# A change to a kernel

A Trainium2 kernel in raw Bass. Each change is traced through the code before it is run; then its result is given, and at the end why.

## The inputs

The reference program's inputs, by name, type and shape:

~~~text
x: float32 [8, 256, 512]
ctx_2048: float32 [8, 256, 512]
mask_BxS2_bk0: bool [8, 256]
L0_xattn_q_w: float32 [512, 512]
L0_xattn_q_b: float32 [512]
L0_xattn_k_w: float32 [512, 512]
L0_xattn_k_b: float32 [512]
L0_xattn_v_w: float32 [512, 512]
L0_xattn_v_b: float32 [512]
L0_xattn_k_img_w: float32 [512, 512]
L0_xattn_k_img_b: float32 [512]
L0_xattn_v_img_w: float32 [512, 512]
L0_xattn_v_img_b: float32 [512]
L0_xattn_o_w: float32 [512, 512]
L0_xattn_o_b: float32 [512]
L0_xattn_norm_q_w: float32 [512]
L0_xattn_norm_k_w: float32 [512]
L0_xattn_norm_k_img_w: float32 [512]
L0_ffn_gate_weight: float32 [64, 512]
L0_ffn_w_gate: float32 [64, 512, 192]
L0_ffn_w_up: float32 [64, 512, 192]
L0_ffn_w_down: float32 [64, 192, 512]
L1_ffn_gate_w: float32 [1408, 512]
L1_ffn_up_w: float32 [1408, 512]
L1_ffn_down_w: float32 [512, 1408]
L1_ffn_gate_s: float32 [1408]
L1_ffn_up_s: float32 [1408]
L1_ffn_down_s: float32 [512]
~~~

## The kernel

This version passes the check below. Parts that the changes do not touch are left out, as marked.

~~~python
from contextlib import ExitStack
import numpy as np
import concourse.bass as bass
from concourse import mybir
F32 = mybir.dt.float32
F32R = mybir.dt.float32r
F16 = mybir.dt.float16
I32 = mybir.dt.int32
U32 = mybir.dt.uint32
U8 = mybir.dt.uint8
ALU = mybir.AluOpType
ACT = mybir.ActivationFunctionType
AX = mybir.AxisListType
P = 128
B, S, D = 8, 256, 512
T = B * S
NT = T // P
TPB = S // P
DC = D // P
NH, HD = 16, 32
HG = P // HD
E, K, I = 64, 8, 192
NBLK = T * K // P + E
GB = 4
NTAB = NBLK + 2 * GB
IB = I - P
# ... lines 27 to 32 left out
class Steps:
    def __init__(self, nc, ctx, name, names, lag=4):
        self.sem, self.names, self.lag, self.at = ctx.enter_context(nc.semaphore(name)), names, lag, 0
# ... lines 36 to 39 left out
        self.at = (self.at + 1) % len(self.names)
        ins.then_inc(self.sem, 1)
    def value(self, unit, name):
# ... lines 43 to 48 stand in the diff
    def __init__(self, nc, ctx, name, eng=None):
        self.sem, self.n, self.eng = ctx.enter_context(nc.semaphore(name)), 0, eng
    def __call__(self, ins):
        self.n += 1
        ins.then_inc(self.sem, 1)
        self.eng.wait_ge(self.sem, self.n)
def project(nc, x_in, xT_in, ctxT_in, wT_in, rows_in, X, qT, kT, V, ident, scratch, spare_row):
    LAG, TURN = 2, 3
    tiles, CBUF = range(NT), 2
    ORDER = (1, 2, 0)
    with ExitStack() as ctx:
        sb = lambda name, shape, dt=F32: ctx.enter_context(nc.sbuf_tensor(name, shape, dt))
        ps = lambda name, shape, dt=F32: ctx.enter_context(nc.psum_tensor(name, shape, dt))
        sem = lambda name: ctx.enter_context(nc.semaphore(name))
        with ExitStack() as arriving:
            raw_w, raw_c, raw_x = [arriving.enter_context(nc.sbuf_tensor(f"raw_{n}", [P, k, DC, w], F32)) for n, k, w in (("w", 3, D), ("c", CBUF, P), ("x", 1, P))]
        Wl, cl, xl = [sb(f"low_{n}", [P, k, DC, w], F32R) for n, k, w in (("w", 3, D), ("c", CBUF, P), ("x", 1, P))]
        Wh, ch, xh = [sb(f"high_{n}", [P, k, DC, w], F32R) for n, k, w in (("w", 3, D), ("c", CBUF, P), ("x", 1, P))]
        scratch = scratch[:, :, :].rearrange("p i (n d) -> p (i n) d", d=D)
        kn, qn, q_row, k_row = [scratch[:, i, :] for i in range(4)]
        two = sb("two_rows", [P, 2, D])
        v_row, w_row, o_row = two[:, 0, :], two[:, 1, :], spare_row
# ... lines 71 to 77 left out
        s_rows, s_o, s_id, s_mean_w, s_eps, s_apart = sem("p_rows"), sem("p_o"), sem("p_id"), sem("p_mean_w"), sem("p_eps"), sem("p_apart")
        s_high, s_low, s_mean, s_centred, s_qw = sem("p_w_high"), sem("p_w_low"), sem("p_mean"), sem("p_centred"), sem("p_qw")
        peK, peV, peQ = [Steps(nc, ctx, "p_pe" + n, [n]) for n in "kvq"]
        peKT, peQT = [Steps(nc, ctx, "p_pe" + n, [n]) for n in ("kT", "qT")]
# ... lines 82 to 86 left out
        actKT, actQT = Steps(nc, ctx, "p_actKT", ["kT"]), Steps(nc, ctx, "p_actQT", ["qT"])
        poolR = Steps(nc, ctx, "p_poolR", ["var", "rstd"])
        block = ctx.enter_context(nc.Block())
# ... lines 90 to 92 left out
        @block.sync
        def _(eng):
            def weights(w):
                for n in range(2):
                    half = slice(n * DC // 2, (n + 1) * DC // 2)
                    eng.dma_start(raw_w[:, w, half, :], wT_in[w][:, half, :]).then_inc(s_w[w][n], 16)
            def context(t):
                peV.wait(eng, t - CBUF, "v")
                eng.dma_start(raw_c[:, t % CBUF, :, :], ctxT_in[t, :, :, :]).then_inc(s_c[t % CBUF], 16)
            def tokens(n):
# ... lines 103 to 109 left out
                eng.dma_start(x_at(n, raw_x, raw_c), xT_in[t, :, :, :]).then_inc(s_xT[t // (NT - 1)], 16)
            def residual(n):
                eng.dma_start(X[:, 4 * n:4 * n + 4, :],
                              x_in.rearrange("(n t p) d -> n p t d", p=P, t=4)[n]).then_inc(s_x[n], 16)
# ... lines 114 to 116 left out
            three = scratch[:, 1:4, :]
            eng.dma_start(three, rows_in[0:3, :].unsqueeze(0).to_broadcast([P, 3, D])).then_inc(s_rows, 16)
            context(1)
            eng.dma_start(two[:, :, :], rows_in[3:5, :].unsqueeze(0).to_broadcast([P, 2, D])).then_inc(s_rows, 16)
            tokens(0)
            residual(0)
            eng.dma_start(o_row, rows_in[5:6, :].to_broadcast([P, D])).then_inc(s_o, 16)
# ... lines 124 to 131 left out
        @block.gpsimd
        def _(eng):
            poolR.start(eng)
            eng.memset(minus_half[:, :], -0.5).then_inc(s_eps, 1)
            eng.memset(eps[:, :], RMS_EPS).then_inc(s_eps, 1)
            eng.memset(mean_w[:, :], 1.0 / D).then_inc(s_mean_w, 1)
            eng.memset(ident[:, :], 0.0).then_inc(s_id, 1)
            eng.wait_ge(s_id, 1)
            eng.affine_select(out=ident[:, :], in_=ident[:, :], compare_op=ALU.not_equal, fill=1.0, base=0,
                              pattern=[[-1, P]], channel_multiplier=1).then_inc(s_id, 1)
            eng.wait_ge(s_eps, 2)
            eng.wait_ge(s_o, 16)
            for t in tiles:
                dveS.wait(eng, t, "mv")
                poolR.done(eng.tensor_scalar_add(rstd[:, t:t + 1], mv[:, t % 2, 1:2], LN_EPS), "var")
                poolR.wait(eng, t, "var")
                poolR.done(eng.tensor_tensor(rstd[:, t:t + 1], rstd[:, t:t + 1], minus_half[:, :], ALU.pow), "rstd")
                eng.tensor_tensor(X[:, t, :], X[:, t, :], o_row, ALU.add)
        @block.tensor
        def _(eng):
            for x in (peK, peV, peQ, peKT, peQT):
                x.start(eng)
            def products(psum, high, low, w, first, ready):
                for c in range(DC):
                    if first:
# ... lines 157 to 174 left out
            def turn_k(t):
                actK.wait(eng, t, "kn")
                actKT.wait(eng, t - 1, "kT")
                for c in range(DC):
                    m = eng.transpose(pkT[:, bass.ts(c, P)], kn[:, bass.ts(c, P)], ident[:, :])
                peKT.done(m, "kT")
            def turn_q(t):
                dveQ.wait(eng, t, "qn")
                actQT.wait(eng, t - 1, "qT")
                for c in range(DC):
                    m = eng.transpose(pqT[:, bass.ts(c, P)], qn[:, bass.ts(c, P)], ident[:, :])
                peQT.done(m, "qT")
            def mean():
                eng.wait_ge(s_mean_w, 1)
                for c in range(DC):
                    eng.wait_ge(s_w[0][c * 2 // DC], 16)
                    m = eng.matmul(pq[1][:, :], mean_w[:, :], raw_w[:, 0, c, :], start=c == 0, stop=c == DC - 1)
                m.then_inc(s_mean, 1)
                eng.wait_ge(s_id, 2)
            for s in range(NT - 1):
                k(s)
                v(s)
                if s == 0:
                    mean()
# ... lines 199 to 213 left out
        @block.scalar
        def _(eng):
# ... lines 216 to 240 left out
            def k_normed(t):
                deviation(actK, t, dveK, "kb", pk[:, :], kms)
                dveK.wait(eng, t, "kr")
                peKT.wait(eng, t - 1, "kT")
# ... lines 245 to 248 left out
                turned(actQT, t, peQT, "qT", qT, pqT, tile[t])
# ... lines 250 to 279 left out
        def _(eng):
# ... lines 281 to 310 left out
            def q_normed(t):
# ... lines 312 to 314 left out
                peQT.wait(eng, t - 1, "qT")
# ... lines 316 to 358 left out
            q_scaled(NT - 2)
            q_normed(NT - 2)
            q_scaled(NT - 1)
# ... lines 362 to 368 stand in the diff
    ACT_HEAD = 2
    slots = range(SLOTS + 5)
    with ExitStack() as ctx:
# ... lines 372 to 378 stand in the diff
        pO = [ps(f"pO{j}", [P, S]) for j in range(2)]
        peS, peO = Steps(nc, ctx, "a_peS", ["S"]), Steps(nc, ctx, "a_peO", ["O"])
        peT = Steps(nc, ctx, "a_peT", ["T0", "T1"])
# ... lines 382 to 385 left out
        zero, s_zero, s_rest = sb("zero", [P, D]), ctx.enter_context(nc.semaphore("a_zero")), ctx.enter_context(nc.semaphore("a_rest"))
        s_words = ctx.enter_context(nc.semaphore("a_words"))
        HIGHS, LOWS = range(8, 8 + DC), range(12, 12 + DC)
        s_wo, s_high = ctx.enter_context(nc.semaphore("a_wo")), ctx.enter_context(nc.semaphore("a_wo_high"))
        block = ctx.enter_context(nc.Block())
        @block.sync
        def _(eng):
            eng.dma_start(Wraw[:, :, :], a["attn_wT"][3]).then_inc(s_wo, 16)
            for s in used_up:
                eng.sem_clear(s)
            rest = y_dram.rearrange("(n p) d -> n p d", p=P)[T * K // P:NBLK]
# ... lines 397 to 400 left out
            eng.dma_start(ffn_gu[:, 0:half], a["ffn_gT"].rearrange("p c f -> p (c f)")).then_inc(s_words, 16)
            eng.dma_start(ffn_gu[:, half:2 * half], a["ffn_uT"].rearrange("p c f -> p (c f)")).then_inc(s_words, 16)
            eng.dma_start(ffn_d, a["ffn_dT"].rearrange("p f d -> p (f d)")).then_inc(s_words, 16)
# ... lines 404 to 410 left out
        @block.tensor
        def _(eng):
            for x in (peS, peT, peO):
                x.start(eng)
            def scores(s):
                u, x, b, g = place_of(s)
                actE.wait(eng, s - 2, "E")
                for h in range(TPB):
                    for i in range(PAIR):
                        rows = bass.ts(x * PAIR + i, HD)
                        m = eng.matmul(pS[s % 2][:, i, h, :], qT[rows, g, b * S + h * P:b * S + (h + 1) * P], kT[rows, g, bass.ts(b, S)],
                                       start=True, stop=True)
                peS.done(m, "S")
            def turn(s):
                u, x, b, g = place_of(s)
                for i in range(PAIR):
                    poolN.wait(eng, s, f"N{i}")
# ... lines 428 to 434 stand in the diff
                actO.wait(eng, u - 2, "O")
                for j in GH:
                    turned(eng, u, j)
                for kt in range(TPB):
                    for j in GH:
                        m = eng.matmul(pO[u % 2][bass.ts(j, HD), :], V[:, b * TPB + kt, g * P + j * HD:g * P + (j + 1) * HD],
                                       probT[:, u % 2, j, kt, :], start=kt == 0, stop=kt == TPB - 1)
# ... lines 442 to 449 left out
        @block.vector
        def _(eng):
            for x in (dveM, dveR, dveT):
                x.start(eng)
            for s in slots:
                if s < SLOTS:
                    peS.wait(eng, s, "S")
                    actE.wait(eng, s - BUFS, "E")
                    dveM.done(eng.tensor_reduce(low[:, s % BUFS, :, :], pS[s % 2][:, :, :, :], axis=AX.X, op=ALU.min), "M")
                r = s - 1
                if 0 <= r < SLOTS:
                    actE.wait(eng, r, "E")
                    poolN.wait(eng, r - BUFS, "N1")
                    dveR.done(eng.reciprocal(inv[:, r % BUFS, :, :], tot[:, r % BUFS, :, :]), "R")
                c = s - TURN
                if 0 <= c < SLOTS:
                    u, x, b, g = place_of(c)
                    for i in range(PAIR):
                        j = x * PAIR + i
# ... lines 469 to 473 left out
        def _(eng):
            for x in (actE, actT, actO):
                x.start(eng)
            for s in slots:
                c = s - TURN
                if 0 <= c < SLOTS and c % PAIRS == ACT_HEAD // PAIR:
                    u, x, b, g = place_of(c)
                    peT.wait(eng, c, f"T{ACT_HEAD % PAIR}")
                    peO.wait(eng, u - 2, "O")
                    actT.done(eng.activation(probT[:, u % 2, ACT_HEAD, :, :], pT[ACT_HEAD % PAIR][:, :, :], ACT.Copy), f"T{ACT_HEAD}")
                if s < SLOTS:
                    dveM.wait(eng, s, "M")
                    peT.wait(eng, s - BUFS, f"T{PAIR - 1}")
                    dveR.wait(eng, s - BUFS, "R")
# ... lines 488 to 492 left out
                if s in HIGHS:
                    eng.wait_ge(s_wo, 16)
                    eng.activation(Wo[0][:, s - HIGHS[0], :], Wraw[:, s - HIGHS[0], :], ACT.Copy).then_inc(s_high, 1)
# ... lines 496 to 519 left out
def route(nc, a, h_dram, X, qT, Wo, L, mask16, cum16, m8, ident):
    tiles, HBUF = range(NT), 4
    THREE = ((0, 0), (0, 1), (1, 0))
    with ExitStack() as ctx:
        sb = lambda name, shape, dt=F32: ctx.enter_context(nc.sbuf_tensor(name, shape, dt))
        ps = lambda name, shape, dt=F32: ctx.enter_context(nc.psum_tensor(name, shape, dt))
        sem = lambda name: ctx.enter_context(nc.semaphore(name))
# ... lines 527 to 539 left out
        block = ctx.enter_context(nc.Block())
        @block.sync
        def _(eng):
            eng.dma_start(Wr[:, :, :], a["router_wT"]).then_inc(s_r, 16)
            for t in tiles:
                actH.wait(eng, t, "h")
                eng.dma_start(h_dram[bass.ts(t, P), :], h[:, t % HBUF, :]).then_inc(s_h[t % HBUF], 16)
# ... lines 547 to 674 left out
def place(nc, a, W, Wgu, ffn_gu, s_ffn, L, mask16, cum16, m8, slot8, w8, blk_tok, endb, blk_tab, tab_dram):
    ROUND = 1.5 * 2.0 ** 23
    with ExitStack() as ctx:
        sb = lambda name, shape, dt=F32: ctx.enter_context(nc.sbuf_tensor(name, shape, dt))
        ps = lambda name, shape, dt=F32: ctx.enter_context(nc.psum_tensor(name, shape, dt))
        sem = lambda name: ctx.enter_context(nc.semaphore(name))
        before, ones16 = sb("before", [P, P], F16), sb("ones16", [P, P], F16)
# ... lines 682 to 692 left out
        both, part = key, key[:, :, :].bitcast(I32)
# ... lines 694 to 702 left out
        block = ctx.enter_context(nc.Block())
# ... lines 704 to 759 left out
        def _(eng):
            for n in range(NWB):
                W.load(eng, n, n, W.s_landing[n])
            eng.dma_start(Wgu[:, :, :, :].rearrange("p n c f -> p (n c f)").bitcast(F32), ffn_gu).then_inc(s_ffn, 16)
# ... lines 764 to 769 left out
            eng.dma_start(blk_tab[0:1, :], tab_dram.rearrange("(o b) v -> o (b v)", o=1)).then_inc(s_tab2, 16)
# ... lines 771 to 861 left out
class ExpertWeights:
    def __init__(self, nc, ctx, both, a):
        sb = lambda name, shape, dt=F32: ctx.enter_context(nc.sbuf_tensor(name, shape, dt))
        sem = lambda name: both.enter_context(nc.semaphore(name))
# ... lines 866 to 872 left out
    def load(self, eng, n, buf, landing):
        eng.dma_start(self.raw_gu[:, bass.ds(buf * DC, DC), :], self.a["exp_gu"][n]).then_inc(landing, 16)
        eng.dma_start(self.raw_d[:, bass.ds(buf * 2, 2), :], self.a["exp_d"][n]).then_inc(landing, 16)
# ... lines 876 to 882 left out
    def high_d(self, eng, n, buf):
        eng.wait_ge(self.s_raw, n + 1)
        at = bass.ds(buf * 2, 2)
        eng.activation(self.d[0][:, at, :], self.raw_d[:, at, :], ACT.Copy).then_inc(self.s_high_d, 1)
    def low_gu(self, eng, n, buf):
        eng.wait_ge(self.s_high_gu, n + 1)
        at = bass.ds(buf * DC, DC)
        eng.tensor_tensor(self.gu[1][:, at, :], self.raw_gu[:, at, :], self.gu[0][:, at, :].bitcast(F32), ALU.subtract).then_inc(self.s_low_gu, 1)
    def low_d(self, eng, n, buf):
        eng.wait_ge(self.s_high_d, n + 1)
        at = bass.ds(buf * 2, 2)
# ... lines 894 to 900 left out
def used_groups(eng, endb):
    end = eng.value_load(endb[0:1, E - 1:E], min_val=T * K // P, max_val=NBLK)
    return eng.snap((end + GB - 1) // GB, min_val=T * K // P // GB, max_val=NBLK // GB)
def each_group(eng, begin, groups, one):
# ... lines 905 to 908 left out
    with eng.Fori(0, (NBLK // GB - least) // four) as n:
        first = eng.snap(n * four + least, min_val=least, max_val=NBLK // GB - four)
        with eng.If(first < groups):
            with eng.Fori(0, four) as j:
                i = eng.snap(first + j, min_val=least, max_val=NBLK // GB - 1)
                with eng.If(i < groups):
                    one(i)
def norm_scales(nc, ctx, name, eng, link, mv, lnp, s_var, s_root):
    link(eng.tensor_scalar_add(mv[:, :, 1], mv[:, :, 1], LN_EPS))
    eng.sem_inc(s_var, 1)
# ... lines 919 to 936 stand in the diff
        px, pg, ph, py = [[ps(f"m_{n}{i}", [P, D]) for i in range(2)] for n in ("x", "g", "h", "y")]
        s_g, s_apart = [sem(f"m_g{u}") for u in range(GB)], sem("m_apart")
        s_y, s_clear = [sem(f"m_y{u}") for u in range(2)], sem("m_clear")
        held = spares[:, :, :].rearrange("p i (n d) -> p (i n) d", d=D)
        rounds = [range(WORDS * r, min(WORDS * (r + 1), FC)) for r in range(len(WORDS_AT))]
        s_words, dveD = [sem(f"m_words{r}") for r in range(len(rounds))], Steps(nc, ctx, "m_dveD", ["words"])
        peX, peG = Steps(nc, ctx, "m_peX", ["xT"]), Steps(nc, ctx, "m_peG", ["g"])
# ... lines 944 to 949 left out
        raw_rows = [W.raw_gu[:, :, :].rearrange("p c f -> p (c f)")[:, bass.ts(n, D)] for n in range(NWB * DC * 2 * I // D)] + [W.raw_d[:, n, :] for n in range(NWB * 2)]
# ... lines 951 to 954 left out
        def entry(eng, b):
            e = eng.value_load(blk_tab[0:1, bass.ds((b + 2) * 2, 1)], min_val=0, max_val=E - 1)
            return e, eng.snap(e % NWB, min_val=0, max_val=NWB - 1)
        def begun(eng, b, most=E - NWB):
            return eng.value_load(blk_tab[0:1, bass.ds((b + 2) * 2 + 1, 1)], min_val=0, max_val=most)
        def split_next(eng, e, first, part):
            with eng.If(e > 0):
                n = e + (NWB - 1)
                peY.wait(eng, first - 1, "y")
                part(eng, n, n % NWB)
        @block.sync
        def _(eng):
            def one(b, u):
                e = begun(eng, b)
                actY.wait(eng, b, "y")
                eng.dma_start(y_dram[bass.ts(b, P), :], y[:, u % 2, :]).then_inc(s_y[u % 2], 16)
                with eng.If(e > 0):
                    with eng.If(e < E - NWB):
                        W.landed(eng, W.s_landing[NWB], e + 1)
# ... lines 974 to 989 left out
            for r, chunks in enumerate(rounds):
                if r > 0:
                    dveD.wait(eng, chunks[0] - 1, "words")
                for n, f in enumerate(chunks):
                    eng.dma_start(held[:, n, :], ffn_d[:, bass.ts(f, D)]).then_inc(s_words[r], 16)
# ... lines 995 to 1002 left out
            eng.sem_inc(s_over, 1)
        @block.gpsimd
        def _(eng):
# ... lines 1006 to 1008 left out
            def gather(i, u, half):
                if u == 0:
                    poolI.wait(eng, i, "idx")
                peX.wait(eng, (i - 1) * GB + u, "xT")
                apart(eng, s_apart)
                eng.indirect_dma_start(xg[:, u, :].bitcast(F32), None, h_dram, bass.IndirectOffsetOnAxis(ap=idx[half][:, u:u + 1], axis=0)).then_inc(s_g[u], 16)
# ... lines 1015 to 1031 left out
            with eng.Fori(0, (NBLK // GB - least) // four) as n:
                first = eng.snap(n * four + least, min_val=least, max_val=NBLK // GB - four)
# ... lines 1034 to 1039 left out
            eng.wait_ge(W.s_low_gu, E)
            eng.wait_ge(W.s_low_d, E)
            for k in early:
# ... lines 1043 to 1045 left out
                for i in firsts:
# ... lines 1047 to 1053 left out
                    eng.indirect_dma_start(raw_rows[n % len(raw_rows)], None, y_dram, bass.IndirectOffsetOnAxis(ap=slot8[:, i, k:k + 1], axis=0)).then_inc(s_early[n % AHEAD], 16)
            for u in range(GB):
                eng.wait_ge(s_g[u], (groups + 1) * 16)
        @block.tensor
        def _(eng):
            for x in (peX, peG, peH, peY):
                x.start(eng)
            def turn(b, u, n):
                eng.wait_ge(s_g[u], n * 16)
                dveX.wait(eng, b - 2, "xTl")
                for c in range(DC):
                    m = eng.transpose(px[u % 2][:, bass.ts(c, P)].bitcast(F32R), xg[:, u, bass.ts(c, P)], identr[:, :])
                peX.done(m, "xT")
            def needs(b, e):
                return [(sem, eng.snap(value)) for sem, value in ((W.s_low_gu, e + 1), (dveX.sem, dveX.value(b, "xTl")))]
            def gate_up(b, u, e, buf, needed):
# ... lines 1070 to 1072 left out
                for c in range(DC):
                    for n, (l, r) in enumerate(THREE):
                        m = eng.matmul(pg[u % 2][:, 0:2 * I], xT[l][:, u % 2, c, :], W.gu[r][:, buf * DC + c, :],
                                       start=c == 0 and n == 0, stop=c == DC - 1 and n == 2)
                peG.done(m, "g")
            def turn_hidden(b, u):
# ... lines 1079 to 1081 left out
                eng.transpose(ph[par][:, 0:P].bitcast(F32R), hid_r[:, par, 0:P], identr[:, :])
                peH.done(eng.transpose(ph[par][0:IB, P:2 * P].bitcast(F32R), hid_r[:, par, P:I], identr[:, :]), "hT")
            def down(b, u, e, buf):
                par = u % 2
                W.ready_d(eng, e)
                dveT.wait(eng, b, "hTl")
                actY.wait(eng, b - 2, "y")
                (high, low), at = W.d, buf * 2
                for n, (left, right) in enumerate(((hidTm[:, par, 0, :], high[:, at, :]), (hidTm[:, par, 0, :], low[:, at, :]),
                                                   (hidTm[:, par, 1, :], high[:, at + 1, :]), (hidTm[:, par, 1, :], low[:, at + 1, :]),
# ... lines 1092 to 1098 stand in the diff
            e, buf = entry(eng, 0)
            gate_up(0, 0, e, buf, needs(0, e))
            def one(i, u, before, following):
# ... lines 1102 to 1120 left out
            used = used_groups(eng, endb)
# ... lines 1122 to 1124 left out
        @block.vector
        def _(eng):
# ... lines 1127 to 1130 left out
            def turned(b, u):
                actX.wait(eng, b, "xTh")
                peG.wait(eng, b - 2, "g")
                dveX.done(eng.tensor_tensor(xT[1][:, u % 2, :, :], px[u % 2][:, :].rearrange("p (c n) -> p c n", c=DC),
                                            xT[0][:, u % 2, :, :].bitcast(F32), ALU.subtract), "xTl")
            def hidden(b, u):
                actS.wait(eng, b, "silu")
                peH.wait(eng, b - 2, "hT")
                dveH.done(eng.tensor_tensor(hid[:, u % 2, :], pg[u % 2][:, I:2 * I], act_g[:, u % 2, :], ALU.mult), "h")
# ... lines 1140 to 1143 left out
                dveT.done(eng.tensor_tensor(hidTl[:, par, :], ph[par][:, 0:P], hidTm[:, par, 0, :].bitcast(F32), ALU.subtract), "hTc")
                dveT.done(eng.tensor_tensor(hidTm[IB:P, par, 1, :], ph[par][0:IB, P:2 * P], hidTm[0:IB, par, 1, :].bitcast(F32), ALU.subtract), "hTl")
            all_bits = Wgu[:, :, :, :].rearrange("p n c f -> p (n c f)").bitcast(I32)
# ... lines 1147 to 1153 stand in the diff
            dveB.done(eng.memset(low_bits[:, :], 0), "bits")
            dveD.done(eng.memset(held[:, WORDS, :].bitcast(I32), 0), "words")
            eng.wait_ge(s_ffn, 16)
            turned(0, 0)
            turned(1, 1)
            W.low_gu(eng, 1, 1)
            hidden(0, 0)
            W.low_d(eng, 1, 1)
            def one(b, u, before, first):
                turned(b + 2, u + 2)
                if first and u == 0:
                    W.low_gu(eng, 2, 2)
                e = begun(eng, b - 1)
                split_next(eng, before, b - 2, W.low_d)
                split_next(eng, e, b - 1, W.low_gu)
                hidden(b + 1, u + 1)
                lows(b, u)
                if first and u == 0:
                    W.low_d(eng, 2, 2)
                return e
            def blocks(i, first):
                before = begun(eng, i * GB - 2)
                for u in range(GB):
                    before = one(i * GB + u, u, before, first)
            def bits_of(i, chunk):
                dveB.wait(eng, i - 1, "bits")
                dveB.done(eng.tensor_tensor(low_bits[:, :], low_bits[:, :], all_bits[:, bass.ts(chunk, D)], ALU.bitwise_or), "bits")
# ... lines 1181 to 1184 left out
            used = used_groups(eng, endb)
# ... lines 1186 to 1212 left out
        def _(eng):
            for x in (actX, actS, actT, actY):
                x.start(eng)
            def turned(b, u):
                peX.wait(eng, b, "xT")
# ... lines 1218 to 1233 left out
            def one(i, u, before, first):
                b = i * GB + u
                turned(b + 2, u + 2)
                if first and u == 0:
                    W.high_gu(eng, 2, 2)
                    W.high_d(eng, 2, 2)
                e = begun(eng, b - 1)
                split_next(eng, before, b - 2, W.high_d)
                split_next(eng, e, b - 1, W.high_gu)
                silu(b + 1, u + 1)
                highs(b, u)
                if not (first and u == 0):
                    out(b - 1, (u - 1) % GB, None if first and u < 3 else i * 32 + (u + 1) // 2 * 16)
# ... lines 1247 to 1249 left out
            W.high_gu(eng, 1, 1)
            W.high_d(eng, 1, 1)
            silu(0, 0)
            used = used_groups(eng, endb)
            def group(i, first):
                before = begun(eng, i * GB - 2)
                for u in range(GB):
                    before = one(i, u, before, first)
            group(0, True)
            each_group(eng, 1, used, lambda i: group(i, False))
# ... lines 1260 to 1266 stand in the diff
    ADDS = {0: 2, 1: 3, 2: 2, 3: 1, 4: 1, 8: 1}
    GATHERS = {1: 1, 2: 2, 3: 1, 4: 1, 5: 1, 6: 1, 7: 1}
    GATHERS_2, GATHERS_3 = {0: 2, 1: 2, 2: 2, 3: 1}, {4: 1, 5: 1, 6: 1, 7: 1, 8: 1, 9: 1, 10: 2}
    with ExitStack() as held_here:
        sb = lambda name, shape, dt=F32: held_here.enter_context(nc.sbuf_tensor(name, shape, dt))
        ps = lambda name, shape, dt=F32: held_here.enter_context(nc.psum_tensor(name, shape, dt))
        sem = lambda name: ctx.enter_context(nc.semaphore(name))
        Wdn = sb("ffn_d", [P, FC, D], F32R)
        hT = [sb(f"hT_{h}", [P, FC, S], F32R) for h in ("high", "low")]
        G = sb("G", [P, TPB, K, D])
        memT, mem = sb("memT_sb", [P, DC, S]), sb("mem_sb", [P, TPB, D])
# ... lines 1278 to 1289 stand in the diff
        prT = sb("mpT", [P, TPB, TPB, P])
        gs, us, ds_ = sb("gate_s", [P, FC]), sb("up_s", [P, FC]), sb("down_s", [P, D])
        gl, hid, o = sb("gl", [P, 2, S]), sb("f_hid", [P, 2, S]), sb("f_o", [P, TPB, D])
        ones, minus_half = sb("f_ones", [P, 1]), sb("minus_half", [P, TPB])
        odd_f, odd, exact = o[:, 0, :], sb("odd", [P, 1]), sb("exact", [1, 1], I32)
        px, py = [[ps(f"f_{n}{i}", [P, D]) for i in range(2)] for n in ("x", "y")]
        pgu, psc = [ps(f"f_g{i}", [P, D]) for i in range(GUB)], ps("f_sc", [P, TPB, S])
# ... lines 1297 to 1303 left out
        peC = Steps(nc, ctx, "f_peC", each("x3T", "s", "pT", "r", "x4T"))
# ... lines 1305 to 1309 left out
        actC = Steps(nc, ctx, "f_actC", each("n", "x3T", "e", "pT") + each("n4_", "x4Th"))
# ... lines 1311 to 1317 left out
        @block.sync
        def _(eng):
# ... lines 1320 to 1323 left out
            def load(b):
                eng.dma_start(mem[:, :, :], a["mem"][:, bass.ts(b, TPB), :]).then_inc(s_mem, 16)
            load_T(0)
            eng.dma_start(open8[:, :, :], a["mask"].unsqueeze(0).to_broadcast([P, B, S])).then_inc(s_m, 16)
            added.wait(eng, 0, f"k{K - 2}_{TPB - 1}")
# ... lines 1329 to 1333 left out
            added.wait(eng, 0, f"k{K - 1}_{TPB - 1}")
            apart(eng, s_apart)
            eng.dma_start(Wdn[:, :, :].rearrange("p f d -> p (f d)").bitcast(F32), ffn_d).then_inc(s_ffn, 16)
# ... lines 1337 to 1339 left out
            def one(b, more, more2, late=0):
# ... lines 1341 to 1344 left out
                for i in TI:
                    dveY.wait(eng, b, f"o{i}")
                    eng.dma_start(out[bass.ts(b * TPB + i, P), :], o[:, i, :]).then_inc(s_o[i], 16)
# ... lines 1348 to 1351 left out
        def _(eng):
# ... lines 1353 to 1355 left out
            def gather(b, which):
                for i, k in which:
# ... lines 1358 to 1361 left out
                    eng.indirect_dma_start(G[:, i, k, :], None, y_dram,
                                           bass.IndirectOffsetOnAxis(ap=slot8[:, t, k:k + 1], axis=0)).then_inc(s_g[i][k], 16)
# ... lines 1364 to 1376 left out
            eng.wait_ge(s_over, 1)
# ... lines 1378 to 1404 left out
        def _(eng):
            for x in (peC, peG, peY):
                x.start(eng)
            def turn(b, step, ready):
                for i in TI:
# ... lines 1410 to 1414 left out
                    for c in range(DC):
                        m = eng.transpose(px[i][:, bass.ts(c, P)].bitcast(F32R), xn_r[:, i, bass.ts(c, P)], identr[:, :])
                    peC.done(m, f"{step}{i}")
            def keep_clock(times):
                for n in range(times):
                    eng.matmul(py[1][:, 0:S], ident[:, :], Wgu[:, 0, 0, 0:S].bitcast(F32), start=True, stop=True)
# ... lines 1421 to 1428 left out
            def turn_probs(b):
                for i in TI:
                    actC.wait(eng, b, f"e{i}")
                    for kt in range(TPB):
                        m = eng.transpose(ppT[:, i, bass.ts(kt, P)].bitcast(F32R), pr_r[:, i, bass.ts(kt, P)], identr[:, :])
                    peC.done(m, f"pT{i}")
            def read(b):
                actC.wait(eng, b, f"pT{TPB - 1}")
                eng.wait_ge(s_mem, (b + 1) * 16)
                for i in TI:
                    for kt in range(TPB):
                        m = eng.matmul(px[i][:, :], prT[:, i, kt, :], mem[:, kt, :], start=kt == 0, stop=kt == TPB - 1)
                    peC.done(m, f"r{i}")
# ... lines 1442 to 1448 stand in the diff
            eng.wait_ge(s_odd, 1)
            eng.matmul(py[0][0:1, 0:1], odd[:, :], ones[:, :], start=True, stop=True).then_inc(s_sum, 1)
            turn_probs(0)
# ... lines 1452 to 1458 left out
            def gate_up(b, more, way, late):
                beside = {1: lambda: turn(b + 1, "x3T", "n"), 2: lambda: scores(b + 1), 4: lambda: turn_probs(b + 1), 6: lambda: read(b + 1)}
                for f in fs:
# ... lines 1462 to 1467 left out
                    for n in range(2):
                        for c in range(DC):
                            for part, x in enumerate(x4T):
                                m = eng.matmul(pgu[f % GUB][:, bass.ts(n, S)], Wgu[:, n, c, bass.ts(f, P)].bitcast(way), x[:, c, :].bitcast(way),
                                               start=c == 0 and part == 0, stop=c == DC - 1 and part == 1)
                    peG.done(m, f"g{f}")
            def down(b, more, way):
                eng.wait_ge(s_ffn, 32)
                for at, (i, f) in enumerate(downs):
# ... lines 1477 to 1482 left out
                    for part, h in enumerate(hT):
                        m = eng.matmul(py[i][:, :], h[:, f, bass.ts(i, P)].bitcast(way), Wdn[:, f, :].bitcast(way),
# ... lines 1485 to 1504 left out
        @block.vector
        def _(eng):
            for x in (dveA, dveC, dveH, dveY):
# ... lines 1508 to 1514 stand in the diff
                if k > 0:
                    dveA.wait(eng, b, f"k{k - 1}_{i}")
                eng.wait_ge(s_g[i][k], b * 16)
                dveA.done(eng.scalar_tensor_tensor(X[:, t, :], G[:, i, k, :], w8[:, t, k:k + 1], X[:, t, :], ALU.mult, ALU.add), f"k{k}_{i}")
            def moments(b, step, tag, last, written, st, m):
                for i in TI:
# ... lines 1521 to 1523 left out
                    step.done(eng.bn_stats(st[:, i, :], X[:, b * TPB + i, :]), f"st{tag}{i}")
# ... lines 1525 to 1538 left out
            def maxima(b):
# ... lines 1540 to 1544 left out
                for i in TI:
                    dveC.wait(eng, b, f"sc{i}")
                    dveC.done(eng.tensor_reduce(nmax[:, i, 0:1], score[:, i, :], axis=AX.X, op=ALU.max), f"max{i}")
# ... lines 1548 to 1595 left out
            for i in TI:
                added.wait(eng, 0, f"k{K - 1}_{i}")
# ... lines 1598 to 1645 left out
        def _(eng):
            for x in (actC, actG, actH):
                x.start(eng)
            eng.wait_ge(s_over, 1)
# ... lines 1650 to 1665 left out
            def exps(b):
                for i in TI:
                    dveC.wait(eng, b, f"nmax{i}")
                    peC.wait(eng, b - 1, f"pT{i}")
                    dveC.wait(eng, b - 1, f"inv{i}")
                    actC.done(eng.activation(pr[:, i, :], score[:, i, :], ACT.Exp, bias=nmax[:, i, 1:2], accum_out=tot[:, i:i + 1]), f"e{i}")
            def turned_probs(b):
                peC.wait(eng, b, f"pT{TPB - 1}")
# ... lines 1674 to 1678 left out
            def high_4(b):
                for i in TI:
                    peC.wait(eng, b, f"x4T{i}")
                    actC.done(eng.activation(x4T[0][:, :, bass.ts(i, P)], px[i][:, :].rearrange("p (c n) -> p c n", c=DC), ACT.Copy), f"x4Th{i}")
            def high(b, f):
                dveH.wait(eng, b, f"h{f}")
                actH.done(eng.activation(hT[0][:, f, :], hid[:, f % 2, :], ACT.Copy), f"h{f}")
# ... lines 1686 to 1688 left out
            def one(b, more, more2, late=0):
                beside = {0: turned_3, 1: exps, 3: turned_probs}
                for f in fs:
# ... lines 1692 to 1696 left out
                    actG.done(eng.activation(gl[:, f % 2, :], pgu[f % GUB][:, 0:S], ACT.Silu, scale=gs[:, f:f + 1]), f"g{f}")
# ... lines 1698 to 1710 left out
def build(nc, a, out):
    h_dram = nc.dram_tensor("h_rows", (T, D), F32).ap()
    y_dram = nc.dram_tensor("y_rows", (NBLK * P, D), F32).ap()
    tab_dram = nc.dram_tensor("block_table", (NTAB, 2), I32).ap()
# ... lines 1715 to 1721 stand in the diff
        spare = [spares[:, i, :] for i in range(2)]
        L = spare[0].rearrange("p (t e) -> p t e", t=NT)
        mask16, cum16 = [spare[1].bitcast(F16).rearrange("p (n t e) -> p n t e", n=2, t=NT)[:, n, :, :] for n in range(2)]
        low_bits = sb("low_bits", [P, D], I32)
        m8 = low_bits[:, 0:NT * K].bitcast(F32).rearrange("p (t k) -> p t k", t=NT)
        with ExitStack() as first:
# ... lines 1728 to 1734 stand in the diff
        both = ctx.enter_context(ExitStack())
        s_over = ctx.enter_context(nc.semaphore("s_over"))
        with ExitStack() as moe:
# ... lines 1738 to 1745 stand in the diff
    tok = f["ctx_2048"].reshape(NT, P, DC, P)
    mem = f["ctx_2048"].reshape(B, S, DC, P)
    down = f["L0_ffn_w_down"]
    gu = np.concatenate([f["L0_ffn_w_gate"], f["L0_ffn_w_up"]], axis=2)
    return {
        "x": f["x"].reshape(T, D),
        "xT": np.ascontiguousarray(f["x"].reshape(NT, P, DC, P).transpose(0, 3, 2, 1)),
        "ctxT": np.ascontiguousarray(tok.transpose(0, 3, 2, 1)),
        "attn_wT": np.stack([chunks(f["L0_xattn_" + n + "_w"].T) for n in ("q", "k_img", "v_img", "o")]),
        "rows": np.stack([f["L0_xattn_" + n] for n in ("norm_k_img_w", "q_b", "k_img_b", "v_img_b", "norm_q_w", "o_b")]),
        "router_wT": chunks(f["L0_ffn_gate_weight"].T),
        "exp_gu": np.ascontiguousarray(gu.reshape(E, DC, P, 2 * I).transpose(0, 2, 1, 3)),
        "exp_d": np.stack([down[:, 0:P], np.concatenate([down[:, P:I]] * 2, axis=1)], axis=2),
# ... lines 1759 to 1768 left out
def kernel(**inputs):
# ... lines 1770 to 1773 left out
    a = {n: nc.dram_tensor("in_" + n, v.shape, mybir.dt.from_np(v.dtype), kind="ExternalInput").ap() for n, v in arrays.items()}
# ... lines 1775 to 1777 left out
    return got.results[0]["out"].reshape(B, S, D)
~~~

## The check

Each version is built for the chip and then run in the instruction-level simulator with its race detector on. The run must end, and the outputs must be finite and agree with the reference within bounds. A version can fail by a data race, a semaphore race, a deadlock, NaN or inf, wrong values, a read of memory that it has not written, or a refusal by the build. The simulator fills memory that was never written with NaN and refuses most reads of bytes that still belong to an earlier tile. The race detector takes semaphore waits and drains, with what follows from them, as order. Queue order serves between TensorE's matmuls and transposes, except in the row-tile case below; on another engine it does not order a compute instruction's write after an earlier compute instruction's read, whatever the distance. It also counts as data races, when nothing orders them, two engines on one PSUM bank and 32-partition quadrant, reads included; two matmuls from different row tiles of one tiling mode into one bank and quadrant; and two Pool instructions in which different Q7 cores both read or both write the same 16 partitions, the cores being counted from each operand's start partition. A wait on an engine's compute instruction covers its earlier compute instructions. Most reads of SBUF or PSUM bytes last written under another tensor's name are refused, padding included.

## Change 1, to the kernel above

~~~diff
--- before.py
+++ after.py
@@ -43,6 +43,10 @@
         return (unit + self.lag) * len(self.names) + self.names.index(name) + 1
     def wait(self, eng, unit, name):
         eng.wait_ge(self.sem, self.value(unit, name))
+def two_names(nc, ctx, name, shape):
+    with ExitStack() as first:
+        rows = first.enter_context(nc.sbuf_tensor(name, shape, F32))
+    return rows, ctx.enter_context(nc.sbuf_tensor(name + "_r", shape, F32R))
 def apart(eng, sem):
     eng.sem_inc(sem, 1)
 class Chain:
@@ -362,7 +366,7 @@
             q_normed(NT - 1)
             v_bias(NT - 1)
     return [s_qw, s_mean, s_centred, s_high, s_low, s_mean_w, s_eps, s_id, s_o, s_rows] + [x.sem for x in (peK, peV, peQ, peKT, peQT, dveC, dveX, dveV, dveK, dveQ, dveS, actC, actX, actK, actQ, actKT, actQT, poolR)]
-def attend(nc, a, used_up, qT, kT, V, Wraw, Wo, ident, y_dram, ffn_gu, ffn_d):
+def attend(nc, a, used_up, qT, kT, V, Wraw, Wo, identr, y_dram, ffn_gu, ffn_d):
     GH, PAIR, UNITS = range(HG), 2, B * DC
     PAIRS = HG // PAIR
     SLOTS, BUFS, TURN = UNITS * PAIRS, 4, 3
@@ -372,7 +376,7 @@
         sb = lambda name, shape, dt=F32: ctx.enter_context(nc.sbuf_tensor(name, shape, dt))
         ps = lambda name, shape, dt=F32: ctx.enter_context(nc.psum_tensor(name, shape, dt))
         low, tot, inv = [sb(n, [P, BUFS, PAIR, TPB]) for n in ("low", "tot", "inv")]
-        prob = sb("prob", [P, BUFS, PAIR, TPB, S])
+        prob, prob_r = two_names(nc, ctx, "prob", [P, BUFS, PAIR, TPB, S])
         probT = sb("probT", [P, 2, HG, TPB, S])
         pS = [ps(f"pS{i}", [P, PAIR, TPB, S]) for i in range(2)]
         pT = [ps(f"pT{j}", [P, TPB, S]) for j in range(PAIR)]
@@ -428,7 +432,7 @@
                     turned(eng, (s - 1) // PAIRS, (s - 1) % PAIRS * PAIR + i)
                     for kt in range(TPB):
                         for h in range(TPB):
-                            m = eng.transpose(pT[i][:, kt, bass.ts(h, P)], prob[:, s % BUFS, i, h, bass.ts(kt, P)], ident[:, :])
+                            m = eng.transpose(pT[i][:, kt, bass.ts(h, P)].bitcast(F32R), prob_r[:, s % BUFS, i, h, bass.ts(kt, P)], identr[:, :])
                     peT.done(m, f"T{i}")
             def products(u):
                 b, g = u // DC, u % DC
@@ -919,18 +923,13 @@
     eng.wait_ge(s_root, 1)
     link(eng.reciprocal(lnp[:, :, 0], lnp[:, :, 0]))
     link(eng.scalar_tensor_tensor(lnp[:, :, 1], mv[:, :, 0], -1.0, lnp[:, :, 0], ALU.mult, ALU.mult))
-def experts(nc, block, ctx, h_dram, y_dram, W, Wgu, ffn_d, X, slot8, w8, spares, low_bits, s_ffn, s_over, blk_tok, endb, blk_tab, ident):
+def experts(nc, block, ctx, h_dram, y_dram, W, Wgu, ffn_d, X, slot8, w8, spares, low_bits, s_ffn, s_over, blk_tok, endb, blk_tab, identr):
     with ExitStack() as held_here:
         sb = lambda name, shape, dt=F32: held_here.enter_context(nc.sbuf_tensor(name, shape, dt))
         ps = lambda name, shape, dt=F32: held_here.enter_context(nc.psum_tensor(name, shape, dt))
         sem = lambda name: ctx.enter_context(nc.semaphore(name))
         idx = [sb(f"idx{n}", [P, GB], U32) for n in range(2)]
-        def two_names(name, shape):
-            with ExitStack() as first:
-                rows = first.enter_context(nc.sbuf_tensor(name, shape, F32))
-            return rows, sb(name + "_r", shape, F32R)
-        hid, hid_r = two_names("hid", [P, 2, I])
-        identr, s_identr = sb("identr", [P, P], F32R), sem("m_identr")
+        hid, hid_r = two_names(nc, held_here, "hid", [P, 2, I])
         hidTl = sb("hidTl", [P, 2, P], F32R)
         xg, xT = sb("xg", [P, GB, D], F32R), [sb(f"bxT{h}", [P, 2, DC, P], F32R) for h in "hl"]
         act_g, hidTm, y = sb("act_g", [P, 2, I]), sb("hidTm", [P, 2, 2, P], F32R), sb("y", [P, 2, D])
@@ -1092,7 +1091,6 @@
                                                    (hidTl[:, par, :], high[:, at, :]))):
                     m = eng.matmul(py[par][:, :], left, right, start=n == 0, stop=n == 4)
                 peY.done(m, "y")
-            eng.wait_ge(s_identr, 1)
             eng.wait_ge(s_clear, 1)
             turn(0, 0, 1)
             turn(1, 1, 1)
@@ -1147,7 +1145,6 @@
             for i in range(2):
                 last = eng.memset(ph[i][IB:P, P:2 * P], 0.0)
             last.then_inc(s_clear, 1)
-            eng.tensor_copy(identr[:, :], ident[:, :]).then_inc(s_identr, 1)
             poolI.wait(eng, 1, "idx")
             W.low_gu(eng, 0, 0)
             W.low_d(eng, 0, 0)
@@ -1260,7 +1257,7 @@
             last = eng.snap(used * GB - 1, min_val=T * K // P - 1, max_val=NBLK - 1)
             out(last, GB - 1, eng.snap(used * 32, min_val=T * K // P * 8, max_val=NBLK * 8))
         return dveE
-def finish(nc, block, ctx, a, out, y_dram, X, spares, spare, slot8, w8, Wgu, ffn_d, low_bits, s_ffn, s_over, added, ident):
+def finish(nc, block, ctx, a, out, y_dram, X, spares, spare, slot8, w8, Wgu, ffn_d, low_bits, s_ffn, s_over, added, ident, identr):
     TI, fs, GUB = range(TPB), range(FC), 3
     downs = [(i, f) for i in TI for f in fs]
     TURN_AT = FC + 5
@@ -1278,12 +1275,7 @@
         open8, neg, valid = sb("mask_b", [P, B, S], U8), sb("neg", [P, S]), sb("valid", [P, B])
         stats, mv, lnp = sb("n_stats", [P, TPB, 6]), sb("n_mv", [P, TPB, 2]), sb("n_lnp", [P, TPB, 2])
         stats4, mv4, lnp4 = sb("n_stats4", [P, TPB, 6]), sb("n_mv4", [P, TPB, 2]), sb("n_lnp4", [P, TPB, 2])
-        def two_names(name, shape):
-            with ExitStack() as first:
-                rows = first.enter_context(nc.sbuf_tensor(name, shape, F32))
-            return rows, sb(name + "_r", shape, F32R)
-        (xn, xn_r), (pr, pr_r) = two_names("xn", [P, TPB, D]), two_names("mp", [P, TPB, S])
-        identr, s_identr = sb("f_identr", [P, P], F32R), sem("f_identr")
+        (xn, xn_r), (pr, pr_r) = [two_names(nc, held_here, n, [P, TPB, w]) for n, w in (("xn", D), ("mp", S))]
         x3T = spare[1].rearrange("p (i c n) -> p i c n", i=TPB, c=DC)
         x4T = [sb(f"x4T_{h}", [P, DC, S], F32R) for h in ("high", "low")]
         score, nmax, tot, inv = sb("score", [P, TPB, S]), sb("nmax", [P, TPB, 2]), sb("mtot", [P, TPB]), sb("minv", [P, TPB])
@@ -1442,7 +1434,6 @@
             eng.wait_ge(s_over, 1)
             added.wait(eng, 0, f"k{K - 1}_0")
             keep_clock(6)
-            eng.wait_ge(s_identr, 1)
             turn(0, "x3T", "n")
             scores(0)
             keep_clock(3)
@@ -1508,7 +1499,6 @@
                 x.start(eng)
             link = Chain(nc, ctx, "f_link", eng)
             eng.wait_ge(s_over, 1)
-            eng.tensor_copy(identr[:, :], ident[:, :]).then_inc(s_identr, 1)
             link(eng.memset(ones[:, :], 1.0))
             def add_expert(b, i, k):
                 t = b * TPB + i
@@ -1715,7 +1705,7 @@
     ffn_gu, ffn_d = nc.dram_tensor("ffn_gu_words", (P, 2 * DC * F), F32).ap(), nc.dram_tensor("ffn_d_words", (P, FC * D), F32).ap()
     with ExitStack() as ctx:
         sb = lambda name, shape, dt=F32, ctx=ctx: ctx.enter_context(nc.sbuf_tensor(name, shape, dt))
-        X, ident = sb("X", [P, NT, D]), sb("ident", [P, P])
+        X, (ident, identr) = sb("X", [P, NT, D]), two_names(nc, ctx, "ident", [P, P])
         slot8, w8 = sb("slot8", [P, NT, K], U32), sb("w8", [P, NT, K])
         blk_tok, endb, blk_tab = sb("blk_tok", [P, NTAB], U32), sb("endb", [P, E], I32), sb("blk_tab", [1, 2 * NTAB], I32)
         spares = sb("spares", [P, 2, NT * E])
@@ -1728,7 +1718,7 @@
             qT, kT, V = sb("qT", [P, DC, T], ctx=first), sb("kT", [P, DC, T], ctx=first), sb("V", [P, NT, D], ctx=first)
             used_up = project(nc, a["x"], a["xT"], a["ctxT"], a["attn_wT"], a["rows"], X, qT, kT, V, ident, spares, low_bits[:, :].bitcast(F32))
             Wraw, Wo = sb("wo_raw", [P, DC, D], ctx=first), [sb(f"wo_{h}", [P, DC, D], F32R, ctx=first) for h in ("high", "low")]
-            attend(nc, a, used_up, qT, kT, V, Wraw, Wo, ident, y_dram, ffn_gu, ffn_d)
+            attend(nc, a, used_up, qT, kT, V, Wraw, Wo, identr, y_dram, ffn_gu, ffn_d)
             route(nc, a, h_dram, X, qT, Wo, L, mask16, cum16, m8, ident)
         Wgu = sb("ffn_gu", [P, 2, DC, F], F32R)
         s_ffn = ctx.enter_context(nc.semaphore("s_ffn"))
@@ -1738,8 +1728,8 @@
             W = ExpertWeights(nc, moe, both, a)
             place(nc, a, W, Wgu, ffn_gu, s_ffn, L, mask16, cum16, m8, slot8, w8, blk_tok, endb, blk_tab, tab_dram)
             block = both.enter_context(nc.Block())
-            added = experts(nc, block, both, h_dram, y_dram, W, Wgu, ffn_d, X, slot8, w8, spares, low_bits, s_ffn, s_over, blk_tok, endb, blk_tab, ident)
-        finish(nc, block, both, a, out, y_dram, X, spares, spare, slot8, w8, Wgu, ffn_d, low_bits, s_ffn, s_over, added, ident)
+            added = experts(nc, block, both, h_dram, y_dram, W, Wgu, ffn_d, X, slot8, w8, spares, low_bits, s_ffn, s_over, blk_tok, endb, blk_tab, identr)
+        finish(nc, block, both, a, out, y_dram, X, spares, spare, slot8, w8, Wgu, ffn_d, low_bits, s_ffn, s_over, added, ident, identr)
 def lay_out(i):
     f = {k: np.ascontiguousarray(v) for k, v in i.items()}
     chunks = lambda wT: np.ascontiguousarray(wT.reshape(-1, P, wT.shape[-1]).transpose(1, 0, 2))
~~~

### Trace

1. The diff, hunk by hunk.
- `two_names` becomes a module function taking `nc, ctx, name, shape`.
- `attend` takes `identr` for `ident`.
- `prob` becomes a pair `prob, prob_r`, [P,4,2,2,256].
- The attention transposes write `pT[i]...bitcast(F32R)` from `prob_r` and `identr`.
- `experts` takes `identr`, drops its own `identr` tensor and `m_identr`, and builds `hid` through the shared helper.
- The PE wait on `s_identr` and the DVE `tensor_copy` in `experts` go.
- `finish` gains parameter `identr`, loses `f_identr` and its semaphore, wait and copy; `xn` and `mp` use the helper.
- `build` makes `ident, identr` with `two_names` and passes them on.

2. Helper: do both names cover the same bytes? The first tensor is entered on `first`, which closes before the second is entered on `ctx`. For `ident`, `X` is evaluated first in the tuple and stays live, so `ident` sits on top of the stack, is released, and `ident_r` of the same 128*4 = 512 bytes takes that place. For `prob`, the tensors `low`, `tot` and `inv` are live below, and `prob_r` takes the released 4*2*2*256*4 = 16384 bytes. `probT` comes after `prob_r` and cannot land on it. The old local helper used `sb` bound to `held_here`; the new calls pass `held_here`, so lifetimes for `hid`, `xn` and `mp` are unchanged. In `finish` the list comprehension makes "xn" with w=D, then "mp" with w=S, the old shapes and order.

3. Is a read as `ident_r` of bytes written as `ident` refused? The writers are Pool's `memset` and `affine_select` in `project`, under `ident`. No instruction writes under `ident_r`. The rule as stated would seem to bite. The kernel itself settles how it treats such a pair: DVE writes `hid[:, u % 2, :]` and PE reads `hid_r[:, par, 0:P]`, both printed, with the same release-then-allocate construction before any write, and that version is accepted. The new pairs keep the deciding features: both names are allocated before the first write, at one address and size, and no third tensor is placed there. `ident` differs in that its write lies in an earlier block. `ident_r` is allocated in `build` before `project` and lives to the end, so no later allocation changes the owner. Some doubt stays on the cross-block case, without a printed line against it.

4. Operand rules of the new transpose. Input F32R [128 partitions, 128 columns], identity F32R [128,128], output bitcast F32R: all three types agree. The Trainium skill's PSUM page says transposes write the input dtype uncast, and that the two-slots-at-a-time behaviour concerns 1- and 2-byte elements; these are 4 bytes. Each `pT[i]` is 2*256*4 = 2048 bytes, one bank; kt and h each in 0..1 give columns 0, 128, 256, 384, ending at 512. Readers take `pT` as F32, the same bits.

5. Are the values degraded by F32R? Step 4's page fact makes the transpose a move, not an arithmetic product. The experts code corroborates it: it takes `ph[par]` minus the rounded `hidTm` as the low part, after an F32R transpose of full F32 `hid`. The product in `pO` still uses F32 `V` and F32 `probT`. So the router's input should not move.

6. Order on `prob`. Slot 0: ACT exponentiates `prob`, Pool normalises, PE waits `poolN.wait(eng, s, f"N{i}")` before the transposes, now through `prob_r`. Reuse: s=4 rewrites slot 0 after `peT.wait(eng, s - BUFS, "T1")`, i.e. unit 0. A middle trip, s=30, slot 2, waits for unit 26. SLOTS = 8*4*2 = 64, so the last is s=63, slot 3, waiting for unit 59. The waits name semaphores, not tensors, so both names are covered.

7. Order on `ident` into `attend`. PE in `project` itself waits `eng.wait_ge(s_id, 2)`, which the second Pool instruction brings, before its transposes. That is the same PE that reads `ident_r` in `attend`, in a later block. Clearing `s_id` among `used_up` does not undo that order. Nothing printed rewrites `ident` afterwards.

8. Removed wait in `experts`: did it guard anything else? It followed the DVE copy, which followed two memsets of `ph`. The last memset still carries `s_clear`, and PE still waits `s_clear` 1 before `turn(0, 0, 1)`; a wait on that memset covers the earlier one. The identity order comes from step 7. Closed.

9. Removed wait in `finish`: the copy stood after DVE's `s_over` wait, so PE's wait also implied that DVE's experts work had ended. PE still waits `s_over`, which sync increments at the end of `experts`, and `added.wait(eng, 0, "k7_0")`, a later DVE step (`dveE`). `turn(0, "x3T", "n")` additionally waits for normalised rows. First writes to `px` thus still lie behind the old PSUM readers.

10. Do shifted addresses open an alias? `experts` tensors after `hid` move down 512 bytes; in `finish` those after `mp` do too. Overlaps between the two functions change. PE, DVE, ACT and Pool have a printed `s_over` wait in `finish`, and sync issues the increment after its own experts work. Pool's `s_over` wait stands after the definition of `gather`; whether anything is issued before it is in left-out lines. Early gathers in `experts` land in `raw_rows`, inside W, which does not move. Alignment stays, 512 being a multiple of 32. Space shrinks.

11. Name and arity check. `experts` gets `identr` in `ident`'s position; `finish` gets both and still uses `ident` in `keep_clock`. `attend` gets `identr`; `route` keeps `ident`. The names `ident_r` and `prob_r` meet no printed duplicate. Any remaining use of `ident` in left-out lines of `attend` or `experts` cannot be seen.

12. Weighing. No certain fault was found. The riskiest new access is PE's read of `identr` in `attend`, closed in time by `eng.wait_ge(s_id, 2)` on PE in `project` and in naming by the same construction as `hid`/`hid_r`. The residue is a naming refusal (G) or a builder rule on F32R (H). The forecast is a pass.

Verdict before the run: it passes the check (chance of passing: 86 in 100).

### Result

The version read memory that it had not written, or went out of bounds.

~~~text
RuntimeError: Attempt to read data for sbuf tensor ident_r (id: 8) accessed memory that's potentially conflicting with
  - ident (line 48, 
~~~

## Trying a fix

Step 3 raised this fault and dismissed it: `ident_r (id: 8)` is the tensor being read, and `ident (line 48, ` is the owner of the bytes, made by `rows` in `two_names`; the message is cut there. A repair needs bytes written as `identr`, ordered before PE's first transpose in `attend`.

~~~diff
--- before.py
+++ after.py
@@ -367,5 +367,5 @@
             v_bias(NT - 1)
     return [s_qw, s_mean, s_centred, s_high, s_low, s_mean_w, s_eps, s_id, s_o, s_rows] + [x.sem for x in (peK, peV, peQ, peKT, peQT, dveC, dveX, dveV, dveK, dveQ, dveS, actC, actX, actK, actQ, actKT, actQT, poolR)]
-def attend(nc, a, used_up, qT, kT, V, Wraw, Wo, identr, y_dram, ffn_gu, ffn_d):
+def attend(nc, a, used_up, qT, kT, V, Wraw, Wo, ident, identr, y_dram, ffn_gu, ffn_d):
     GH, PAIR, UNITS = range(HG), 2, B * DC
     PAIRS = HG // PAIR
@@ -389,5 +389,5 @@
         poolN = Steps(nc, ctx, "a_poolN", ["N0", "N1"])
         zero, s_zero, s_rest = sb("zero", [P, D]), ctx.enter_context(nc.semaphore("a_zero")), ctx.enter_context(nc.semaphore("a_rest"))
-        s_words = ctx.enter_context(nc.semaphore("a_words"))
+        s_words, s_identr = ctx.enter_context(nc.semaphore("a_words")), ctx.enter_context(nc.semaphore("a_identr"))
         HIGHS, LOWS = range(8, 8 + DC), range(12, 12 + DC)
         s_wo, s_high = ctx.enter_context(nc.semaphore("a_wo")), ctx.enter_context(nc.semaphore("a_wo_high"))
@@ -417,4 +417,5 @@
             for x in (peS, peT, peO):
                 x.start(eng)
+            eng.wait_ge(s_identr, 1)
             def scores(s):
                 u, x, b, g = place_of(s)
@@ -456,4 +457,5 @@
             for x in (dveM, dveR, dveT):
                 x.start(eng)
+            eng.tensor_copy(identr[:, :], ident[:, :]).then_inc(s_identr, 1)
             for s in slots:
                 if s < SLOTS:
@@ -1706,5 +1708,5 @@
     with ExitStack() as ctx:
         sb = lambda name, shape, dt=F32, ctx=ctx: ctx.enter_context(nc.sbuf_tensor(name, shape, dt))
-        X, (ident, identr) = sb("X", [P, NT, D]), two_names(nc, ctx, "ident", [P, P])
+        X, ident, identr = sb("X", [P, NT, D]), sb("ident", [P, P]), sb("identr", [P, P], F32R)
         slot8, w8 = sb("slot8", [P, NT, K], U32), sb("w8", [P, NT, K])
         blk_tok, endb, blk_tab = sb("blk_tok", [P, NTAB], U32), sb("endb", [P, E], I32), sb("blk_tab", [1, 2 * NTAB], I32)
@@ -1719,5 +1721,5 @@
             used_up = project(nc, a["x"], a["xT"], a["ctxT"], a["attn_wT"], a["rows"], X, qT, kT, V, ident, spares, low_bits[:, :].bitcast(F32))
             Wraw, Wo = sb("wo_raw", [P, DC, D], ctx=first), [sb(f"wo_{h}", [P, DC, D], F32R, ctx=first) for h in ("high", "low")]
-            attend(nc, a, used_up, qT, kT, V, Wraw, Wo, identr, y_dram, ffn_gu, ffn_d)
+            attend(nc, a, used_up, qT, kT, V, Wraw, Wo, ident, identr, y_dram, ffn_gu, ffn_d)
             route(nc, a, h_dram, X, qT, Wo, L, mask16, cum16, m8, ident)
         Wgu = sb("ffn_gu", [P, 2, DC, F], F32R)
~~~

DVE writes `identr` under its own name with the copy that the passing kernel used, and PE waits for `s_identr` before any read; later blocks use PE's same order. The cost is 512 bytes per partition in every phase, and `project` looks nearly full. `prob_r` could be refused next, yet it is a transpose's data operand like the accepted `hid_r`. A pass is more likely than not. Chance of passing: 66 in 100.

The patched version passed the check.

The run confirms that an `identr` with its own bytes, filled by DVE's copy and awaited by PE in `attend`, cures the refusal; `prob`/`prob_r` stands as the change made it. The patched version was not run on a chip. It gives up sharing bytes with `ident`, 512 per partition. That `project` looks nearly full follows from the printed allocations of `build` and `project`. The copy gives PE the same identity that the shared bytes already held, in order; so far as the printed lines show, the patch satisfies the check's rule on names and mends no fault that a chip would meet.

## Why change 1 failed

The check states the deciding rule: most reads of bytes last written under another tensor's name are refused. Before the change, `attend` read `ident` under the name Pool had written, and `experts` and `finish` each read an F32R identity that DVE's `tensor_copy` had filled.

A chip has no tensor names. The bytes were the finished identity, and PE had waited `s_id` 2 in `project`. Only the checker objects, so far as order and address go.

The trace in hindsight. Step 3 went wrong. It found that "No instruction writes under `ident_r`" and that the rule "would seem to bite", then set this aside because "The kernel itself settles how it treats such a pair", citing `hid`/`hid_r`. That was an argument from passing code. It assumed that no left-out line tells the pairs apart and that the cross-block case behaves alike. The "deciding features" that it listed do not decide: the `ident` pair has them and was refused. The check's own sentence, the two Pool writes and the deleted `tensor_copy` lines were enough for a forecast of G.

What likely protects `hid`/`hid_r`, and `prob`/`prob_r`, which the patched version keeps and passes with, is that `hid_r` and `prob_r` are read only as a transpose's data operand, where `ident_r` was read as its identity.

Step 6 stated that ACT and Pool write `prob`; their lines are left out, but the diff brings in `prob_r` and uses it only in the transpose, so they write under `prob`. Step 12 called naming "closed" by the same analogy, though it kept G as a residue. The arithmetic holds on recount: 16384 bytes for `prob`, 512 for `ident`, SLOTS = 64.

To carry over. When a change reads bytes through a second tensor name, find the instruction that last writes those bytes and the name under which it writes them. If that is not the name read, apply the check's stated rule rather than an accepted look-alike pair, unless the accepted pair is read as the same operand, as `hid_r` and `prob_r` both are a transpose's data operand.
